# A change to a kernel

A Trainium2 kernel in raw Bass. Each change is traced through the code before it is run; then its result is given, and at the end why.

## The inputs

The reference program's inputs, by name, type and shape:

~~~text
L0_attn_a_hidden_states: float32 [2, 1024, 256]
L0_attn_a_Wq: float32 [256, 256]
L0_attn_a_bq: float32 [256]
L0_attn_a_Wk: float32 [256, 256]
L0_attn_a_bk: float32 [256]
L0_attn_a_Wv: float32 [256, 256]
L0_attn_a_bv: float32 [256]
L0_attn_a_Wo: float32 [256, 256]
L0_attn_a_bo: float32 [256]
L0_attn_b_wq: float32 [256, 256]
L0_attn_b_wk: float32 [256, 64]
L0_attn_b_wv: float32 [256, 64]
L0_attn_b_wo: float32 [256, 256]
L0_ffn_w_gate: float32 [256, 1024]
L0_ffn_w_up: float32 [256, 1024]
L0_ffn_w_down: float32 [1024, 256]
~~~

## The kernel

This version passes the check below. Parts that the changes do not touch are left out, as marked.

~~~python
from contextlib import ExitStack
import concourse.bass as bass
from concourse import mybir
F32 = mybir.dt.float32
BF16 = mybir.dt.bfloat16
F32R = mybir.dt.float32r
ALU = mybir.AluOpType
ACT = mybir.ActivationFunctionType
AX = mybir.AxisListType
P = 128
BATCH, SEQ, D = 2, 1024, 256
TOKENS = BATCH * SEQ
TILES = TOKENS // P
BT = SEQ // P
DK = D // P
HEADS, HD = 32, 8
KV_HEADS = 8
WINDOW = 128
MASK = -10000000000.0
SCALE = 1.0 / float(HD) ** 0.5
EPS = 1e-5
INNER = 1024
BANK = 512
HALF = SEQ // BANK
GH = 4
GPB = HEADS // GH
GROUPS = BATCH * GPB
PARTS = 3
BLOCKS = 6
RUNS = ((0, 3), (3, 2), (5, 1))
ROWS = HD * BLOCKS
PAR = 64
UNITS = HALF * BT
CHUNKS = GH * BT
CPH = CHUNKS // HALF
LAG = 2
TILE_AT = 10
SHIFT = 3
TURN = 5
LEAD = CHUNKS - 2 * SHIFT
PRING = 4
CH = TOKENS // BANK
CT = BANK // P
BAND_AT = 7 * P
AREA = 23552
TWO_ONES = (1.0019378662109375, -1.0058441162109375)
VW = 32
def masked_blocks(unit):
    qh, kt = divmod(unit, BT)
    return [(kind, kt + kind - qh * (BANK // P)) for kind in (0, 1)
            if kt + kind < BT and (kt + kind) // (BANK // P) == qh]
def chunk_of(c):
    qh, r = divmod(c, CPH)
    head, qt = divmod(r, BT // HALF)
    return qh, head, qt
EVENTS = GH * UNITS + 2 * HALF
POOL_BANKS = (6, 0, 1, 7)
def freed_by(a, g):
    return EVENTS * (GROUPS * a + g)
def exp_event(a, g, u, head, ahead=True):
    start = isinstance(g, int) and g == 0 and u < LAG
    return freed_by(a, g) + GH * u + head + start + (u >= LAG) + (u >= BT + LAG) + (u >= TURN) + (
        u >= BT + TURN and ahead)
def turn_event(a, g, qh):
    if qh:
        return freed_by(a, g) + GH * TURN + 1
    if isinstance(g, int) and g == 0:
        return freed_by(a, 0)
    return freed_by(a, g) - EVENTS + GH * (BT + TURN) + 3
def ctx_event(a, g, qh):
    if qh == 0:
        return freed_by(a, g) + GH * (BT + LAG) + 2
    if isinstance(g, int) and g == GROUPS - 1:
        return freed_by(a, GROUPS) - 1
    return freed_by(a, g) + EVENTS + GH * LAG
def share_banks():
    taken = [("ctx", 0, 0), ("turn", 0, 0)]
    freed = {("turn", 0, 0): turn_event(0, 0, 0)}
    for g in range(GROUPS):
# ... lines 80 to 90 left out
        for qh in range(HALF):
            freed["ctx", g, qh] = ctx_event(0, g, qh)
            if g or qh:
                freed["turn", g, qh] = turn_event(0, g, qh)
    order = sorted(freed, key=freed.get)
# ... lines 96 to 106 left out
BANK_OF, NEEDS = share_banks()
MASKED_UNITS = [u for u in range(UNITS) if masked_blocks(u)]
MPG = len(MASKED_UNITS)
def hybrid_kernel(nc, x_in, wq_a, bq_a, wk_a, bk_a, wv_a, bv_a, wo_a, bo_a,
                  wq_b, wk_b, wv_b, wo_b, w_gate, w_up, w_down, out):
    ctx = ExitStack()
    with ctx:
        def sb(name, shape, dt=F32):
            return ctx.enter_context(nc.sbuf_tensor(name, shape, dt))
        def sem(name):
            return ctx.enter_context(nc.semaphore(name))
        def dram(name, shape, dt):
            return nc.dram_tensor(name, shape, dt, kind="Internal").ap()
        q_stacks = dram("q_stacks", (GROUPS, GH, HD, BLOCKS, SEQ), BF16)
        k_stacks = dram("k_stacks", (GROUPS, GH, HD, BLOCKS, SEQ), BF16)
        k_stacks_b = dram("k_stacks_b", (GROUPS, HD, BLOCKS, SEQ), BF16)
        q_stacks_b = dram("q_stacks_b", (GROUPS, GH, HD, BLOCKS, SEQ), BF16)
        max_rows = dram("max_rows", (2, HALF, 2, PARTS, GH // 2 * BANK), BF16)
        ctx_rows = [dram(f"ctx_rows{a}", (GROUPS, GH, VW, SEQ), F32) for a in range(2)]
        inv_rows = [dram(f"inv_rows{a}", (BATCH, HEADS, SEQ), F32) for a in range(2)]
        x = sb("x", [P, TILES, D])
        xn = sb("xn", [P, BT, D])
        band_out = xn[:].rearrange("p (s t) d -> p s (t d)", s=2)
        xnT_at = nc.sbuf_base
# ... lines 131 to 150 left out
        vsb_b = sb("vsb_b", [P, GROUPS, BT, HD])
        mneg = sb("mneg", [P, HALF, CPH])
        mres1 = sb("mres1", [P, HALF, CPH])
        mres2 = sb("mres2", [P, HALF, CPH])
        nought = sb("nought", [P, HALF, CPH])
        mparts = sb("mparts", [P, HALF, 2, PARTS, CPH // 2], BF16)
        k_max_b = sb("k_max_b", [P, 2, BANK], BF16)
        mT = sb("mT", [CPH * PARTS, HALF, P], BF16)
        sums_at = nc.sbuf_base
        sums = sb("sums", [P, BATCH, 2 * P])
        isums = sb("isums", [P, BATCH, 2 * P])
        area_at = nc.sbuf_base
        area = sb("area", [P, AREA])
        def carve(at, shape, dt):
            n = 1
            for size in shape:
                n *= size
            end = at + n * (4 if dt == F32 else 2) // 4
            assert end <= AREA, end
            v = area[:, at:end]
            if dt != F32:
                v = v.bitcast(dt)
            names = "abcd"[:len(shape)]
            return v.rearrange("p (" + " ".join(names) + ") -> p " + " ".join(names),
                               **dict(zip(names, shape))), end
        probs, at = carve(0, [PRING, GH, BANK], F32)
        ctx_sb, at = carve(at, [HALF, BANK], F32)
        k_max, at = carve(at, [2, GH, BANK], BF16)
        k_st_at = at
        k_st, at = carve(at, [2, GH // 2, SEQ], BF16)
        vaug_at = at
        vaug, at = carve(at, [2, BT, GH, VW], F32)
        q_st_at = at
        q_st, at = carve(at, [2, GH // 2, SEQ], BF16)
        at = q_st_at + GH * SEQ
        q_max_at = at
        q_max, at = carve(at, [2, GH, SEQ], BF16)
        q_max_end = at
        hid, at = carve(0, [2, INNER // P, BANK], F32)
        gated, at = carve(at, [2, BANK], F32)
        mag, at = carve(at, [4, BANK], F32)
        wins, at = carve(at, [6, BANK], BF16)
        tally, at = carve(at, [4, BANK], BF16)
        tally2, at = carve(at, [4, BANK], BF16)
        assert at <= q_st_at
        parts_low, at = carve(0, [4, PARTS, SEQ], BF16)
        resid_low, at = carve(at, [2, BANK], F32)
        assert at <= k_st_at
        parts_mid, at = carve(PRING * GH * BANK, [2, PARTS, SEQ], BF16)
        assert at <= k_st_at
        parts_top, at = carve(q_st_at + GH * SEQ // 2, [1, PARTS, SEQ], BF16)
        parts_high, at = carve(q_st_at, [2, PARTS, SEQ], BF16)
        assert at <= q_max_at
        resid = [[resid_low[:, i] for i in range(2)],
                 [wqkvo[i][:].rearrange("p k n -> p (k n)") for i in range(2)]]
        ctxn, at = carve(q_max_at, [2, DK, BANK], F32)
        inv, at = carve(at, [2, DK, BANK], F32)
        assert at <= q_max_end
        xn_b, at = carve(q_max_at + GH * SEQ // 2, [BT, D], F32)
        assert at <= q_max_end
        parts_far, at = carve(q_max_at + GH * SEQ // 2, [1, PARTS, SEQ], BF16)
        parts = ([parts_low[:, i] for i in range(4)] + [parts_high[:, i] for i in range(2)]
                 + [parts_mid[:, i] for i in range(2)] + [parts_top[:, 0], parts_far[:, 0]])
        def over(name, at, shape):
            return nc.alloc_sbuf_tensor_at(name, shape, F32R, offset=at)
        wg_hi = over("wg_hi", vsb_at, [P, DK, INNER // P, P])
        wg_lo = over("wg_lo", vsb_at + 4 * DK * INNER, [P, DK, INNER // P, P])
        CHUNK_BYTES = 4 * DK * BANK
# ... lines 219 to 226 left out
        def xn_of(k, c):
            return xn_b if k == 2 and c >= 2 else xn
        psum = ctx.enter_context(nc.psum_tensor("psum", [P, 8, BANK], F32))
# ... lines 230 to 232 left out
        wf_loaded = sem("wf_loaded")
        bias_loaded = sem("bias_loaded")
        lead_stored = sem("lead_stored")
        stacks_stored = [sem(f"stacks_stored{i}") for i in range(10)]
        max_loaded = [sem(f"max_stack_loaded{i}") for i in range(2)]
        st_loaded = [sem(f"stack_loaded{i}") for i in range(2)]
        mrow_stored = sem("mrow_stored")
        mrow_loaded = sem("mrow_loaded")
        ctx_stored = sem("ctx_stored")
        sums_loaded = sem("sums_loaded")
        inv_stored = sem("inv_stored")
        ctx_loaded = [sem(f"ctx_loaded{i}") for i in range(2)]
        out_stored = sem("out_stored")
        const_ready = sem("const_ready")
        const_step, ones_set, vaug_set = sem("const_step"), sem("ones_set"), sem("vaug_set")
# ... lines 248 to 256 left out
        mT_ready, bank_freed = sem("mT_ready"), sem("bank_freed")
        st_ready, masked, pv_done = (sem(s) for s in ("st_ready", "masked", "pv_done"))
        isums_ready, ctxn_ready, o_ready = sem("isums_ready"), sem("ctxn_ready"), sem("o_ready")
        mask_started, max_started = sem("mask_started"), sem("max_started")
# ... lines 261 to 264 left out
        QUARTERS = [
# ... lines 266 to 268 left out
        PCH = [2 * len(q) for q in QUARTERS]
        PBASE = [0, BATCH * PCH[0]]
        VCH = [BT // 2, 1]
        VBASE = [0, BATCH * VCH[0]]
        def v_bank(a, b, v):
            if a:
                return 7 if b else 4
            return 4 + v if b == 0 and v < V_EARLY else 6 + v % 2
        ORDER = [[(0, 0), (1, 0), (0, 1), (1, 1), (2, 0), (3, 0), (2, 1), (3, 1)],
                 [(0, 0), (1, 0), (2, 0), (0, 1), (1, 1), (2, 1)]]
        def proj_bank(a, b, i):
            if a == 1 and b == 0:
                return 6 + i % 2
            if a == 1:
                return (0, 1, 2, 0, 1, 0)[i]
            return i % 2 if b else i % 4
        def turned_banks(k, c):
            if k == 2 and c == 3:
                return (0, 1)
            if k % 2 and c == 3:
                return (4, 5)
            return (2, 3) if (k == 2 and c == 2) or (k % 2 and c == 0) else (6, 7)
        O_BANKS = [(2, 3), (4, 5), (6, 7), (6, 7)]
        SD = 16 * len(RUNS)
        NQ = [len(q) for q in QUARTERS]
        QBASE = [0, BATCH * NQ[0]]
        w_a = [[wqkvo[0], wqkvo[1], wqkvo[2], wqkvo[3]], [wqo_b[0], wkv_b[0], wkv_b[1], wqo_b[1]]]
        STACK_DMAS = 64
        V_EARLY = 2
        V_CHUNKS = [(1, 5, CPH + 1, CPH + 3, CPH + 5, CPH + 7), (CPH + 3, CPH + 5, CPH + 7, CPH + 8)]
        V_TILES = BT // len(V_CHUNKS[1])
        P_CHUNKS = [range(0, CPH, 2), range(CPH + 2, CPH + 8, 2)]
        P_FIRST = [0, HALF + 1]
        def in_feed(a, g, c):
            return a == 1 and isinstance(g, int) and g == 0 and c < CPH
        def max_bank(a, g, c):
            return 6 if in_feed(a, g, c) else 2 + 2 * (c % 2)
        def turn_bank(a, g, qh):
            return 6 if in_feed(a, g, CPH * qh) else BANK_OF["turn", g, qh]
        SLOT = [0, 1, 2, 3, 0, 1, 2, 3] + [4, 5, 9, 6, 7, 8]
        def stored(slot, pairs):
            return SD * SLOT[:pairs].count(slot)
        def loads(G, buf):
            return STACK_DMAS // 2 * (G - buf) + STACK_DMAS
        block = ctx.enter_context(nc.Block())
        @block.sync
        def _(sp):
            def load_x(c):
                b, half = divmod(c, HALF)
                sp.dma_start(x[:, c * CT:(c + 1) * CT, :],
                             x_in[b, half * BANK:(half + 1) * BANK].rearrange("(t p) d -> p t d", p=P)
                             ).then_inc(x_loaded[c], 16)
# ... lines 321 to 333 left out
            def load_weights_b():
                for w, src in zip((*wqo_b, *wkv_b), (wq_b, wo_b, wk_b, wv_b)):
                    sp.dma_start(w[:], src.rearrange("(k p) n -> p k n", p=P)).then_inc(w_loaded[1], 16)
            def load_dense_weights():
                for w, src in zip(w_raw, (w_gate, w_up)):
                    sp.dma_start(w, src.rearrange("(k p) n -> p k n", p=P)).then_inc(wf_loaded, 16)
                sp.dma_start(wd[:].rearrange("p (h r) n -> p h r n", h=2),
                             w_down.rearrange("(h p r) n -> p h r n", h=2, r=4)).then_inc(wf_loaded, 16)
# ... lines 342 to 358 left out
            def split_whole(a, b, j):
                sp.wait_ge(lo_done, PBASE[a] + b * PCH[a] + ORDER[a].index((j, 1)) + 1)
# ... lines 361 to 378 left out
            def store_first_stacks():
                for j in range(2):
                    split_whole(0, 0, j)
                    store_rows(0, 0, j, 0, GH * HD, lead_stored)
                sp.wait_ge(lead_stored, 2 * SD)
                load_max_stack(0, 0, 0)
                for j in range(2):
                    store_rows(0, 0, j, GH * HD, P, stacks_stored[SLOT[j]])
            def load_max_rows(a, g, buf):
                for row_half in range(2):
                    lo = PAR * row_half
                    qs = (q_stacks, q_stacks_b)[a]
                    sp.dma_start(q_max[lo:lo + ROWS, buf, :, :],
                                 qs[g].rearrange("a d k t -> (d k) a t")).then_inc(max_loaded[buf], 16)
                    keys = slice(row_half * BANK, (row_half + 1) * BANK)
                    if a == 0:
                        sp.dma_start(k_max[lo:lo + ROWS, buf, :, :],
                                     k_stacks[g, :, :, :, keys].rearrange(
                                         "a d k t -> (d k) a t")).then_inc(max_loaded[buf], 16)
                    else:
                        sp.dma_start(k_max_b[lo:lo + ROWS, buf, :],
                                     k_stacks_b[g, :, :, keys].rearrange("d k t -> (d k) t")
                                     ).then_inc(max_loaded[buf], 16)
            def load_st_rows(a, g, buf):
                for par in range(2):
                    lo = PAR * par
                    qs = (q_stacks, q_stacks_b)[a]
                    sp.dma_start(q_st[lo:lo + ROWS, buf, :, :],
                                 qs[g, par::2].rearrange("a d k t -> (d k) a t")).then_inc(st_loaded[buf], 16)
                    if a == 0:
                        sp.dma_start(k_st[lo:lo + ROWS, buf, :, :],
                                     k_stacks[g, par::2].rearrange("a d k t -> (d k) a t")).then_inc(st_loaded[buf], 16)
                    else:
                        sp.dma_start(k_st[lo:lo + ROWS, buf, 0, :],
                                     k_stacks_b[g].rearrange("d k t -> (d k) t")).then_inc(st_loaded[buf], 16)
            def load_max_stack(a, g, buf):
                if not isinstance(g, int) or g >= 2 or a:
                    sp.wait_ge(max_ready, CHUNKS * (GROUPS * a + g - 1))
                load_max_rows(a, g, buf)
            def load_st_stack(a, g, buf):
                if not isinstance(g, int) or g >= 2 or a:
                    sp.wait_ge(st_ready, GH * UNITS * (GROUPS * a + g - 1))
                load_st_rows(a, g, buf)
            def move_max(a, g, buf, qh):
                n = HALF * (GROUPS * a + g) + qh
                sp.wait_ge(bank_freed, turn_event(a, g, qh) + 1)
                if not isinstance(g, int) or n >= 4:
                    sp.wait_ge(mrow_loaded, 32 * (n - 3))
                sp.dma_start(max_rows[buf, qh].rearrange("a c (i t) -> (a c i) t", t=P),
                             mT[:, qh, :]).then_inc(mrow_stored, 16)
                sp.wait_ge(mrow_stored, 16 * (n + 1))
                for par in range(2):
                    lo = PAR * par + ROWS
                    sp.dma_start(q_st[lo:lo + PARTS, buf, :, qh * BANK:(qh + 1) * BANK],
                                 max_rows[buf, qh, par].rearrange("c (i t) -> c i t", i=GH // 2)
                                 ).then_inc(mrow_loaded, 16)
            def store_ctx(a, g, qh):
                sp.wait_ge(bank_freed, ctx_event(a, g, qh) + 1)
                sp.dma_start(ctx_rows[a][g, :, :, qh * BANK:(qh + 1) * BANK], ctx_sb[:, qh, :]).then_inc(ctx_stored, 16)
            def group(a, g, buf, first=False, ahead=2):
                if ahead >= 1:
                    load_st_stack(a, g + 1, 1 - buf)
                else:
                    store_inverses(a, 0)
                if not first:
                    store_ctx(a, g - 1, 1)
                move_max(a, g, buf, 1)
                if ahead == 2:
                    load_max_stack(a, g + 2, buf)
                elif ahead == 1:
                    sp.wait_ge(max_ready, CHUNKS * (GROUPS * a + g + 1))
                    for c in range(HALF):
                        load_ctx(a, c)
                else:
                    sp.wait_ge(max_ready, CHUNKS * GROUPS * (a + 1))
                    sp.wait_ge(inv_stored, 16 * (BATCH * a + 1))
                    for c in range(HALF):
                        load_inv(a, c)
                store_ctx(a, g, 0)
                if ahead >= 1:
                    move_max(a, g + 1, 1 - buf, 0)
            def stored_all(a, batches):
                n = QBASE[a] + batches * NQ[a]
                for i in sorted(set(SLOT[QBASE[a]:n])):
                    sp.wait_ge(stacks_stored[i], stored(i, n))
            def load_sums(a, b):
                sp.dma_start(sums[:, b, :],
                             ctx_rows[a][b * GPB:(b + 1) * GPB, :, HD, :].rearrange(
                                 "g i (s c) -> g i s c", c=2 * P)).then_inc(sums_loaded, 16)
            def store_inverses(a, b):
                sp.wait_ge(isums_ready, BATCH * a + b + 1)
                sp.dma_start(inv_rows[a][b].rearrange("h (s c) -> h s c", c=2 * P),
                             isums[:, b, :]).then_inc(inv_stored, 16)
            def load_ctx(a, c):
                b, qh = divmod(c, HALF)
                for m in range(DK):
                    g0 = b * GPB + m * (GPB // DK)
                    sp.dma_start(ctxn[:, c % 2, m, :],
                                 ctx_rows[a][g0:g0 + GPB // DK, :, 0:HD, qh * BANK:(qh + 1) * BANK]
                                 ).then_inc(ctx_loaded[c % 2], 16)
            def load_inv(a, c):
                b, qh = divmod(c, HALF)
                hs = HEADS // DK
                for m in range(DK):
                    sp.dma_start(inv[:, c % 2, m, :],
                                 inv_rows[a][b, m * hs:(m + 1) * hs, qh * BANK:(qh + 1) * BANK].rearrange(
                                     "h (o t) -> h o t", o=1).to_broadcast((hs, HD, BANK))
                                 ).then_inc(ctx_loaded[c % 2], 16)
            for a in range(2):
# ... lines 488 to 505 left out
                if a == 0:
                    load_weights_b()
                stored_all(a, BATCH)
                with sp.Fori(0, GPB // 2) as i:
                    group(a, 2 * i + 1, 1)
                    group(a, 2 * i + 2, 0)
                sp.wait_ge(ctx_stored, 16 * (HALF * (GROUPS * a + GPB) + 1))
                load_sums(a, 0)
                group(a, GPB + 1, 1)
                group(a, GPB + 2, 0)
                if a == 0:
                    load_dense_weights()
                with sp.Fori(GPB // 2 + 1, (GROUPS - 4) // 2) as i:
                    group(a, 2 * i + 1, 1)
                    group(a, 2 * i + 2, 0)
                group(a, GROUPS - 3, 1)
                group(a, GROUPS - 2, 0, ahead=1)
                group(a, GROUPS - 1, 1, ahead=0)
                store_ctx(a, GROUPS - 1, 1)
                sp.wait_ge(ctx_stored, 16 * HALF * GROUPS * (a + 1))
                load_sums(a, 1)
                store_inverses(a, 1)
                sp.wait_ge(inv_stored, 16 * BATCH * (a + 1))
                for c in (HALF, HALF + 1):
                    sp.wait_ge(o_ready, 8 * a + 2 * (c - 1))
                    load_ctx(a, c)
# ... lines 532 to 539 left out
        def _(pe):
# ... lines 541 to 559 left out
            def project_half(a, b, i):
# ... lines 561 to 572 left out
                for k in range(DK):
                    mm = pe.matmul(psum[0:rows, proj_bank(a, b, i), :], w_a[a][w][:, k, m * P:m * P + rows],
                                   xnT[:, HALF * b + half, k, :],
                                   start=(k == 0), stop=(k == DK - 1))
                mm.then_inc(proj_ready, 1)
            def project_v(a, b, v, tiles=None):
# ... lines 579 to 587 left out
                if n >= 2:
                    pe.wait_ge(v_done, n - 1)
                for t in tiles or range(per):
                    c, tok = divmod(b * SEQ + (v * per + t) * P, BANK)
                    for k in range(DK):
                        mm = pe.matmul(psum[:, v_bank(a, b, v), t * width:(t + 1) * width], xnT[:, c, k, tok:tok + P],
                                       w_a[a][2][:, k, :], start=(k == 0), stop=(k == DK - 1))
                if not tiles or tiles[-1] == per - 1:
                    mm.then_inc(v_ready, 1)
            def max_scores(a, g, buf, c):
                qh, head, qt = chunk_of(c)
                tile, n = qh * (BT // HALF) + qt, CHUNKS * (GROUPS * a + g) + c
                if c == 0:
                    pe.wait_ge(max_loaded[buf], loads(GROUPS * a + g, buf))
                    if in_feed(a, g, c):
                        pe.wait_ge(rest_done, PBASE[1] + PCH[1])
                if not isinstance(g, int) or n >= 2:
                    pe.wait_ge(max_used, n if in_feed(a, g, c) else n - 1)
                for half in (1, 0):
                    lo = PAR * half
                    mm = pe.matmul(psum[:, max_bank(a, g, c) + half, :],
                                   q_max[lo:lo + ROWS, buf, head, tile * P:(tile + 1) * P],
                                   k_max_b[lo:lo + ROWS, buf, :] if a else k_max[lo:lo + ROWS, buf, head, :],
                                   start=True, stop=True)
                mm.then_inc(max_ready, 1)
            def take_bank(a, *user):
                if NEEDS[user] is not None:
                    pe.wait_ge(bank_freed, freed_by(a, 0) + NEEDS[user] + 1)
                elif a:
                    pe.wait_ge(bank_freed, freed_by(a, 0))
            def turn_max(a, g, qh):
                n = HALF * (GROUPS * a + g) + qh
                pe.wait_ge(mparts_ready, n + 1)
                take_bank(a, "turn", g, qh)
                bank = psum[:, turn_bank(a, g, qh), :].bitcast(BF16)
                pe.transpose(bank[0:CPH * PARTS, 0:P], mparts[:, qh].rearrange("p a c i -> p (a c i)"),
                             ident_bf[:]).then_inc(mT_ready, 1)
            def scores(a, g, buf, u, head, ahead):
                qh, kt = divmod(u, BT)
                if head == 0 and u == 0:
                    pe.wait_ge(st_loaded[buf], loads(GROUPS * a + g, buf))
                if head == 0 and kt == 0:
                    pe.wait_ge(mrow_loaded, 32 * (HALF * (GROUPS * a + g) + qh + 1))
                take_bank(a, "exp", g, u, head)
                lo = PAR * (head % 2)
                pe.matmul(psum[:, BANK_OF["exp", g, u, head], :],
                          k_st[lo:lo + ROWS + PARTS, buf, 0 if a else head // 2, kt * P:(kt + 1) * P],
                          q_st[lo:lo + ROWS + PARTS, buf, head // 2, qh * BANK:(qh + 1) * BANK],
                          start=True, stop=True).then_inc(st_ready, 1)
            def times_v(a, g, buf, u, part, ahead):
                qh, kt = divmod(u, BT)
                if part == 0:
                    if a == 1 and u in MASKED_UNITS:
                        pe.wait_ge(masked, MPG * g + MASKED_UNITS.index(u) + 1)
                    else:
                        pe.wait_ge(bank_freed, exp_event(a, g, u, GH - 1, ahead) + 1)
                    if u == 0:
                        pe.wait_ge(vaug_ready, GROUPS * a + g + 1)
                    if kt == 0:
                        take_bank(a, "ctx", g, qh)
                cols = slice(part * BANK // 2, (part + 1) * BANK // 2)
                for head in range(GH):
                    mm = pe.matmul(psum[head * VW:(head + 1) * VW, BANK_OF["ctx", g, qh], cols], vaug[:, buf, kt, head, :],
                                   probs[:, u % PRING, head, cols], start=(kt == 0 and part == 0),
                                   stop=(kt == BT - 1), skip_group_check=True)
                if part == 1:
                    mm.then_inc(pv_done, 1)
            def group(a, g, buf, first=False, ahead=True):
                for u in range(UNITS):
                    if u == TURN:
                        turn_max(a, g, 1)
                    if u == BT + TURN and ahead:
                        turn_max(a, g + 1, 0)
                    if not ahead and TILE_AT <= u < TILE_AT + CT:
                        project_tile(a, u - TILE_AT)
                    v = (u - LAG) % UNITS
                    of = (a, g, buf, v) if u >= LAG else (a, g - 1, 1 - buf, v)
                    for step in range(2):
                        scores(a, g, buf, u, 2 * step, ahead)
                        c = LEAD + 2 * u + step
                        if c < CHUNKS:
                            max_scores(a, g, buf, c)
                        elif ahead:
                            max_scores(a, g + 1, 1 - buf, c - CHUNKS)
                        if u < LAG and first:
                            scores(a, g, buf, u, 2 * step + 1, ahead)
                        else:
                            scores(a, g, buf, u, 2 * step + 1, ahead)
                            times_v(*of, step, ahead or u < LAG)
# ... lines 677 to 689 left out
            def project_out(a, c):
                for t in range(4):
                    project_tile(a, 4 * c + t)
            def gate_up(f, c, h, leading=(), rows=range(4)):
                pe.wait_ge(ln_evac, 2 * (4 * (2 * f + 1) + c) + 2)
                if f == 0 and c == 0 and h == 0:
                    pe.wait_ge(whole_split, 2 * DK)
                pair = ((wg_hi, wg_lo, 0, gate_ready), (wu_hi, wu_lo, 2, up_ready))
                def times_high(w_hi, w_lo, to, r):
                    for part in (w_hi, w_lo):
                        for k in range(DK):
                            pe.matmul(to, part[:, k, 4 * h + r, :], xd_hi[c][:, k, :],
                                      start=(part is w_hi and k == 0), stop=False)
                def times_low(w_hi, to, r, done):
                    for k in range(DK):
                        mm = pe.matmul(to, w_hi[:, k, 4 * h + r, :], xd_lo[c][:, k, :], start=False,
                                       stop=(k == DK - 1))
                    mm.then_inc(done, 1)
# ... lines 708 to 839 left out
        def _(act):
            def norm(k, c):
                n, lo = 4 * k + c, c % 2 * CT
                act.wait_ge(ln_mv, n + 1)
                if n == 0:
                    act.wait_ge(const_ready, 1)
                act.activation(std[:, lo:lo + CT], mv[:, lo:lo + CT, 1], ACT.Sqrt, bias=eps[:]).then_inc(ln_sd, 1)
            def copy_transposed(k, c):
                n = 4 * k + c
                if k == 1 and c == 0:
                    act.wait_ge(whole_split, 2 * DK)
                for tp in range(2):
                    act.wait_ge(ln_tr, 2 * n + tp + 1)
                    to = xd_hi[c] if k % 2 else xnT[:, c]
                    act.copy(to[:, :, 2 * tp * P:(2 * tp + 2) * P].rearrange("p d (t c) -> p d t c", t=2),
                        psum[:, turned_banks(k, c)[tp], :].rearrange("p (t d c) -> p d t c", t=2, d=DK)
                    ).then_inc(ln_evac, 1)
            def high(a, b, i):
# ... lines 858 to 872 left out
                if a == 0:
                    act.activation(dst, psum[0:rows, proj_bank(a, b, i), :], ACT.Identity,
                                   bias=bqk[:, w, m:m + 1]).then_inc(hi_done, 1)
                else:
                    act.copy(dst, psum[0:rows, proj_bank(a, b, i), :]).then_inc(hi_done, 1)
            def middle(a, b, i):
                j, half = ORDER[a][i]
                w, m, rows = QUARTERS[a][j]
                n, s = PBASE[a] + b * PCH[a] + i, QBASE[a] + b * NQ[a] + j
                act.wait_ge(rest_done, n + 1)
                act.copy(parts[SLOT[s]][0:rows, 1, half * BANK:(half + 1) * BANK],
                         resid[a][n % 2][0:rows, :]).then_inc(mid_done, 1)
            def split_step(a, b, i):
                if i < PCH[a]:
                    high(a, b, i)
                if i:
                    middle(a, b, i - 1)
            def exps(a, g, u, ahead, like):
                G = GROUPS * a + g
                if not isinstance(g, int) or UNITS * G + u >= PRING:
                    act.wait_ge(pv_done, UNITS * G + u - PRING + 1)
                for head in range(GH):
                    act.wait_ge(st_ready, GH * (UNITS * G + u) + head + 1)
                    act.activation(probs[:, u % PRING, head, :],
                                   psum[:, BANK_OF["exp", like, u, head], :], ACT.Exp,
                                   scale=SCALE).then_inc(bank_freed, 1)
            def copy_turned(a, g, qh, like):
                n = HALF * (GROUPS * a + g) + qh
                act.wait_ge(mT_ready, n + 1)
                if not isinstance(g, int) or n >= 2:
                    act.wait_ge(mrow_stored, 16 * (n - 1))
                bank = psum[:, turn_bank(a, like, qh), :].bitcast(BF16)
                act.copy(mT[:, qh, :], bank[0:CPH * PARTS, 0:P]).then_inc(bank_freed, 1)
            def copy_ctx(a, g, qh, like):
                n = HALF * (GROUPS * a + g) + qh
                act.wait_ge(pv_done, UNITS * (GROUPS * a + g) + (qh + 1) * BT)
                if not isinstance(g, int) or n >= 2:
                    act.wait_ge(ctx_stored, 16 * (n - 1))
                act.copy(ctx_sb[:, qh, :], psum[:, BANK_OF["ctx", like, qh], :]).then_inc(bank_freed, 1)
            def group(a, g, like, first=False, ahead=True):
                for u in range(UNITS):
                    if u == LAG and not first:
                        copy_ctx(a, g - 1, 1, like - 1)
                    if u == BT + LAG:
                        copy_ctx(a, g, 0, like)
                    if u == TURN:
                        copy_turned(a, g, 1, like)
                    if u == BT + TURN and ahead:
                        copy_turned(a, g + 1, 0, like + 1)
                    if first and a == 0 and 1 <= u <= 2:
                        stacks_out(0, (u + 1,))
                    if first and a == 1 and u == BT:
                        stacks_out(1, range(3))
                    exps(a, g, u, ahead, like)
            def silu_and_size(f, c, h, turned=None):
                if c == 0 and h == 0:
                    act.wait_ge(ctx_stored, 16 * HALF * GROUPS * (f + 1))
                for r in range(5):
                    n = 32 * f + 8 * c + 4 * h + r
                    if r < 4:
                        act.wait_ge(gate_ready, n + 1)
                        if n >= 2:
                            act.wait_ge(hid_done, n - 1)
                        act.activation(gated[:, r % 2, :], psum[:, r % 2, :], ACT.Silu).then_inc(silu_done, 1)
                    if r == 4 and turned:
                        copy_transposed(*turned)
                    if r:
                        act.wait_ge(hid_done, n)
                        if r == 1 and 8 * f + 2 * c + h:
                            act.wait_ge(wins_done, 3 * (8 * f + 2 * c + h))
                        act.activation(mag[:, r - 1, :], hid[:, c % 2, 4 * h + r - 1, :],
                                       ACT.Abs).then_inc(mag_done, 1)
            def stacks_out(a, quarters):
                n = QBASE[a] + BATCH * NQ[a]
                for i in sorted(SLOT[n - NQ[a] + j] for j in quarters):
                    act.wait_ge(stacks_stored[i], stored(i, n))
            def attend(a):
                if a == 0:
                    copy_turned(a, 0, 0, 0)
                    stacks_out(0, range(2))
                group(a, 0, 0, first=True)
                with act.Fori(0, (GROUPS - 2) // 2) as i:
                    group(a, 2 * i + 1, 1)
                    group(a, 2 * i + 2, 2)
                group(a, GROUPS - 1, GROUPS - 1, ahead=False)
                norm(2 * a + 1, 0)
                copy_ctx(a, GROUPS - 1, 1, GROUPS - 1)
# ... lines 960 to 1016 left out
        def _(dve):
# ... lines 1018 to 1034 left out
            def scale(k, c):
                n, lo = 4 * k + c, c % 2 * CT
                dve.wait_ge(ln_sd, n + 1)
                if k == 2 and c == 2:
                    dve.wait_ge(stacks_stored[9], SD)
                dve.reciprocal(rstd[:, lo:lo + CT], std[:, lo:lo + CT]).then_inc(ln_rstd, 1)
                dve.wait_ge(ln_rstd, n + 1)
                for t in range(CT):
                    if n >= 2 and t % 2 == 0:
                        dve.wait_ge(ln_tr, 2 * (n - 2) + t // 2 + 1)
                    dve.tensor_scalar(xn_of(k, c)[:, lo + t, :], x[:, c * CT + t, :], mv[:, lo + t, 0:1],
                                      rstd[:, lo + t:lo + t + 1], ALU.subtract, ALU.mult).then_inc(ln_xn, 1)
            def norm(k, c):
                measure(k, c)
                scale(k, c)
            def residue(k, c):
                for tp in range(2):
                    dve.wait_ge(ln_evac, 2 * (4 * k + c) + tp + 1)
                    cols = slice(2 * tp * P, (2 * tp + 2) * P)
                    dve.tensor_tensor(xd_lo[c][:, :, cols].rearrange("p d (t c) -> p d t c", t=2),
                                      psum[:, turned_banks(k, c)[tp], :].rearrange("p (t d c) -> p d t c", t=2, d=DK),
                                      xd_hi[c][:, :, cols].bitcast(F32).rearrange("p d (t c) -> p d t c", t=2),
                                      ALU.subtract).then_inc(xd_split, 1)
            def split_dense_weights():
                dve.wait_ge(wf_loaded, 48)
                dve.wait_ge(vaug_ready, GROUPS)
                pairs = [(w_raw[i][:, k, :].rearrange("p (h c r) -> p h r c", h=2, r=4),
                          hi[:, k].rearrange("p (h r) c -> p h r c", h=2),
                          lo[:, k].rearrange("p (h r) c -> p h r c", h=2))
                         for i, (hi, lo) in enumerate(((wg_hi, wg_lo), (wu_hi, wu_lo))) for k in range(DK)]
                for whole, hi, lo in pairs:
                    dve.tensor_copy(hi, whole).then_inc(whole_hi, 1)
                for n, (whole, hi, lo) in enumerate(pairs):
                    dve.wait_ge(whole_hi, n + 1)
                    dve.tensor_tensor(lo, whole, hi.bitcast(F32), ALU.subtract).then_inc(whole_split, 1)
            def copy_v(a, b, v):
# ... lines 1071 to 1078 left out
                else:
                    dve.tensor_copy(
                        vsb_b[:, b * GPB:(b + 1) * GPB, :, :].rearrange("p g k c -> p k g c"),
                        bank.rearrange("p (k g c) -> p k g c", k=BT, g=GPB)).then_inc(v_done, 1)
            def rest(a, b, i):
                j, half = ORDER[a][i]
# ... lines 1085 to 1097 left out
            def low(a, b, i):
                j, half = ORDER[a][i]
                w, m, rows = QUARTERS[a][j]
                n, s = PBASE[a] + b * PCH[a] + i, QBASE[a] + b * NQ[a] + j
                dve.wait_ge(mid_done, n + 1)
                dve.tensor_tensor(parts[SLOT[s]][0:rows, 2, half * BANK:(half + 1) * BANK],
                                  resid[a][n % 2][0:rows, :],
                                  parts[SLOT[s]][0:rows, 1, half * BANK:(half + 1) * BANK],
                                  ALU.subtract).then_inc(lo_done, 1)
            def split_step(a, b, i):
                if i < PCH[a]:
                    rest(a, b, i)
                if i and b == 0:
                    low(a, b, i - 1)
            def maxima(a, g, c):
                qh, head, qt = chunk_of(c)
                r = c % CPH
                G = GROUPS * a + g
# ... lines 1116 to 1130 left out
            def group(a, g):
                for c in range(CHUNKS):
                    maxima(a, g + 1, c)
            def invert_sums(a, b):
                dve.wait_ge(sums_loaded, 16 * (BATCH * a + b + 1))
                dve.reciprocal(isums[:, b, :], sums[:, b, :]).then_inc(isums_ready, 1)
            def divide_ctx(a, c):
                dve.wait_ge(ctx_loaded[c % 2], 64 * (2 * a + c // 2 + 1))
                dve.tensor_tensor(ctxn[:, c % 2], ctxn[:, c % 2], inv[:, c % 2], ALU.mult).then_inc(ctxn_ready, 1)
            def add_attention(a, c):
                for pair in range(2):
                    n = 2 * c + pair
                    dve.wait_ge(o_ready, 8 * a + n + 1)
                    xs = x[:, 2 * n:2 * n + 2, :].rearrange("p t d -> p (t d)")
                    dve.tensor_tensor(xs, psum[:, O_BANKS[c][pair], :], xs, ALU.add).then_inc(x_attended, 1)
            def gated_product(f, c, h, r):
                n = 4 * (8 * f + 2 * c + h) + r
                if c >= 2 and h == 0 and r == 0:
                    dve.wait_ge(down_ready, 8 * f + 2 * (c - 1))
                dve.wait_ge(up_ready, n + 1)
                dve.wait_ge(silu_done, n + 1)
                dve.tensor_tensor(hid[:, c % 2, 4 * h + r, :], psum[:, 2 + r % 2, :], gated[:, r % 2, :],
                                  ALU.mult).then_inc(hid_done, 1)
# ... lines 1154 to 1207 left out
            def add_down(f, c, leading=()):
                for pair in range(2):
                    if leading:
                        maxima(1, 0, leading[2 * pair])
                    dve.wait_ge(down_ready, 8 * f + 2 * c + pair + 1)
                    xs = x[:, 4 * c + 2 * pair:4 * c + 2 * pair + 2, :]
                    dve.tensor_tensor(xs, psum[:, 4 + pair, :].rearrange("p (t d) -> p t d", t=2), xs,
                                      ALU.add).then_inc(x_fed, 1)
                    if leading[2 * pair + 1:]:
                        maxima(1, 0, leading[2 * pair + 1])
# ... lines 1218 to 1303 left out
        def _(pool):
# ... lines 1305 to 1312 left out
            def extend_v(a, g, buf):
                G = GROUPS * a + g
                if not isinstance(g, int) or g >= 2:
                    pool.wait_ge(pv_done, UNITS * (G - 1))
                if isinstance(g, int) and g < 2:
                    pool.wait_ge(v_done, VBASE[a] + (g + 1) * VCH[a])
# ... lines 1319 to 1325 left out
            def low(a, b, i):
                j, half = ORDER[a][i]
                w, m, rows = QUARTERS[a][j]
                n, s = PBASE[a] + b * PCH[a] + i, QBASE[a] + b * NQ[a] + j
                pool.wait_ge(mid_done, n + 1)
                pool.tensor_tensor(parts[SLOT[s]][0:rows, 2, half * BANK:(half + 1) * BANK],
                                  resid[a][n % 2][0:rows, :],
                                  parts[SLOT[s]][0:rows, 1, half * BANK:(half + 1) * BANK],
                                  ALU.subtract).then_inc(lo_done, 1)
            def split_max(a, g, qh):
                G = GROUPS * a + g
                n = HALF * G + qh
                pool.wait_ge(max_used, CHUNKS * G + CPH * (qh + 1))
                if not isinstance(g, int) or n >= 2:
                    pool.wait_ge(mT_ready, n - 1)
                def view(t):
                    return t[:, qh, :].rearrange("p (a i) -> p a i", a=2)
# ... lines 1343 to 1354 left out
            def mask_probs(a, g, u, ahead):
                pool.wait_ge(bank_freed, exp_event(a, g, u, GH - 1, ahead) + 1)
                pool.sem_inc(mask_started, 1)
                for kind, tile in masked_blocks(u):
                    v = probs[:, u % PRING, :, tile * P:(tile + 1) * P]
                    if kind == 0:
                        ins = pool.affine_select(out=v, in_=v, compare_op=ALU.is_ge, fill=0.0, base=0,
                                                 pattern=[[0, GH], [-1, P]], channel_multiplier=1)
                    else:
                        ins = pool.affine_select(out=v, in_=v, compare_op=ALU.is_gt, fill=0.0, base=0,
                                                 pattern=[[0, GH], [1, P]], channel_multiplier=-1)
                ins.then_inc(masked, 1)
            def group(a, g, buf, ahead=True):
                for u in range(UNITS):
                    if u == SHIFT:
                        split_max(a, g, 1)
                    if u == BT + SHIFT and ahead:
                        split_max(a, g + 1, 0)
                    if a == 1 and u in MASKED_UNITS:
                        mask_probs(a, g, u, ahead)
                    if u == 6 and ahead:
                        extend_v(a, g + 1, 1 - buf)
            def make_band():
                pool.memset(band[:], MASK).then_inc(const_step, 1)
                pool.wait_ge(const_step, 2)
                pool.affine_select(out=band[:], in_=band[:], compare_op=ALU.is_ge, fill=0.0, base=WINDOW - BAND_AT,
                                   pattern=[[1, 15 * P]], channel_multiplier=-1).then_inc(const_step, 1)
                pool.wait_ge(const_step, 3)
                pool.affine_select(out=band[:], in_=band[:], compare_op=ALU.is_gt, fill=0.0, base=BAND_AT,
                                   pattern=[[-1, 15 * P]], channel_multiplier=1).then_inc(const_step, 1)
# ... lines 1385 to 1412 left out
_INS = ["L0_attn_a_hidden_states", "L0_attn_a_Wq", "L0_attn_a_bq", "L0_attn_a_Wk", "L0_attn_a_bk", "L0_attn_a_Wv",
        "L0_attn_a_bv", "L0_attn_a_Wo", "L0_attn_a_bo", "L0_attn_b_wq", "L0_attn_b_wk", "L0_attn_b_wv",
        "L0_attn_b_wo", "L0_ffn_w_gate", "L0_ffn_w_up", "L0_ffn_w_down"]
_OUTS = [((2, 1024, 256), "float32")]
def kernel(**inputs):
# ... lines 1418 to 1423 left out
    for name in _INS:
        a = _np.ascontiguousarray(inputs[name])
        arrays[f"in_{name}_dram"] = a
        args.append(nc.dram_tensor(f"in_{name}_dram", a.shape, _mybir.dt.from_np(a.dtype), kind="ExternalInput").ap())
    for i, (shape, dtype) in enumerate(_OUTS):
        dt = _mybir.dt.from_np(_np.dtype(dtype))
        args.append(nc.dram_tensor(f"out_{i}_dram", shape, dt, kind="ExternalOutput").ap())
# ... lines 1431 to 1434 left out
~~~

## The check

Each version is built for the chip and then run in the instruction-level simulator with its race detector on. The run must end, and the outputs must be finite and agree with the reference within bounds. A version can fail by a data race, a semaphore race, a deadlock, NaN or inf, wrong values, a read of memory that it has not written, or a refusal by the build. The simulator fills memory that was never written with NaN and refuses most reads of bytes that still belong to an earlier tile.

## Change 1, to the kernel above

~~~diff
--- before.py
+++ after.py
@@ -121,7 +121,6 @@
         k_stacks = dram("k_stacks", (GROUPS, GH, HD, BLOCKS, SEQ), BF16)
         k_stacks_b = dram("k_stacks_b", (GROUPS, HD, BLOCKS, SEQ), BF16)
         q_stacks_b = dram("q_stacks_b", (GROUPS, GH, HD, BLOCKS, SEQ), BF16)
-        max_rows = dram("max_rows", (2, HALF, 2, PARTS, GH // 2 * BANK), BF16)
         ctx_rows = [dram(f"ctx_rows{a}", (GROUPS, GH, VW, SEQ), F32) for a in range(2)]
         inv_rows = [dram(f"inv_rows{a}", (BATCH, HEADS, SEQ), F32) for a in range(2)]
         x = sb("x", [P, TILES, D])
@@ -236,7 +235,6 @@
         stacks_stored = [sem(f"stacks_stored{i}") for i in range(10)]
         max_loaded = [sem(f"max_stack_loaded{i}") for i in range(2)]
         st_loaded = [sem(f"stack_loaded{i}") for i in range(2)]
-        mrow_stored = sem("mrow_stored")
         mrow_loaded = sem("mrow_loaded")
         ctx_stored = sem("ctx_stored")
         sums_loaded = sem("sums_loaded")
@@ -422,16 +420,12 @@
             def move_max(a, g, buf, qh):
                 n = HALF * (GROUPS * a + g) + qh
                 sp.wait_ge(bank_freed, turn_event(a, g, qh) + 1)
-                if not isinstance(g, int) or n >= 4:
-                    sp.wait_ge(mrow_loaded, 32 * (n - 3))
-                sp.dma_start(max_rows[buf, qh].rearrange("a c (i t) -> (a c i) t", t=P),
-                             mT[:, qh, :]).then_inc(mrow_stored, 16)
-                sp.wait_ge(mrow_stored, 16 * (n + 1))
+                if not isinstance(g, int) or n:
+                    sp.wait_ge(mrow_loaded, 32 * n)
                 for par in range(2):
-                    lo = PAR * par + ROWS
+                    lo, rows = PAR * par + ROWS, PARTS * CPH // 2
                     sp.dma_start(q_st[lo:lo + PARTS, buf, :, qh * BANK:(qh + 1) * BANK],
-                                 max_rows[buf, qh, par].rearrange("c (i t) -> c i t", i=GH // 2)
-                                 ).then_inc(mrow_loaded, 16)
+                                 mT[rows * par:rows * (par + 1), qh, :]).then_inc(mrow_loaded, 16)
             def store_ctx(a, g, qh):
                 sp.wait_ge(bank_freed, ctx_event(a, g, qh) + 1)
                 sp.dma_start(ctx_rows[a][g, :, :, qh * BANK:(qh + 1) * BANK], ctx_sb[:, qh, :]).then_inc(ctx_stored, 16)
@@ -900,7 +894,7 @@
                 n = HALF * (GROUPS * a + g) + qh
                 act.wait_ge(mT_ready, n + 1)
                 if not isinstance(g, int) or n >= 2:
-                    act.wait_ge(mrow_stored, 16 * (n - 1))
+                    act.wait_ge(mrow_loaded, 32 * (n - 1))
                 bank = psum[:, turn_bank(a, like, qh), :].bitcast(BF16)
                 act.copy(mT[:, qh, :], bank[0:CPH * PARTS, 0:P]).then_inc(bank_freed, 1)
             def copy_ctx(a, g, qh, like):
~~~

### Trace

1. The hunks in order.
 - Hunk 1 drops the DRAM tensor `max_rows`.
 - Hunk 2 drops the semaphore `mrow_stored`.
 - Hunk 3 rewrites `move_max` on the SP queue. The wait `mrow_loaded >= 32 * (n - 3)` for `n >= 4` becomes `32 * n` for `n` nonzero. The store of `mT` to DRAM and its wait go. Each of the two loads into `q_st[lo:lo + PARTS, buf, :, ...]` now reads `mT[rows * par:rows * (par + 1), qh, :]`.
 - Hunk 4 makes ACT's `copy_turned` wait on `mrow_loaded >= 32 * (n - 1)` in place of `mrow_stored >= 16 * (n - 1)`.

2. Names. In the printed code, `max_rows` and `mrow_stored` were used only in `move_max` and `copy_turned`, and every such use is replaced. Lines 488 to 505 and 960 to 1016 are left out and could only be checked by sight. The inner `rows` is a new local of `move_max` and shadows nothing that function reads.

3. Constants. GH = 4 and BT = 8, so CHUNKS = 32, CPH = 16, and `mT` has 48 partitions, HALF = 2 and P = 128. `rows` = 3 * 16 // 2 = 24. For par 0 the source is partitions 0..23, for par 1 it is 24..47, each [24, 128], or 3072 elements. The destination is [3, 2, 512], also 3072 elements. Both are BF16, so no cast arises on the SP queue.

4. Is the element order kept? Formerly `max_rows[buf, qh]` with shape [2, 3, 1024] was viewed as `(a c i) t` with t = 128, so row r = a*24 + c*8 + i held DRAM offset a*3072 + c*1024 + i*128. The read side took a = par and viewed `c (i t) -> c i t` with i = 2, t = 512. Source row c*8 + i therefore fed destination row c, head slot i // 4, columns (i % 4)*128 onward. Row 13 gives c = 1, i = 5, slot 1, columns 128..255. In the new form, row 13 of the 24 sits at flat position 1664; the destination's flat 1664 is c = 1 (1024), remainder 640, slot 1, column 128. The two agree, and par 1 begins at row 24, which is a = 1. A flat copy moves the same values.

5. Is a transfer whose two sides have different shapes accepted? `store_ctx` sends `ctx_sb[:, qh, :]`, [128, 512], to a [4, 32, 512] DRAM view, so equal shape is not required. The last dims also differ here, 128 against 512, which that example does not cover. The Trainium skill's DMA page has each side described by its own pattern, picks an engine count that divides both outermost sizes (3 divides 24 and 3), and reports DRAM-to-DRAM transfers with the two sides' dims split differently completing byte-exact. Per engine that is 8 reads of 256 bytes against 2 writes of 1024 bytes.

6. The same page warns of an SBUF pattern whose later dim steps whole partitions. As written, the source has its 24 partitions in dim 0 and 128 elements after it. The destination has 3 partitions in dim 0, then a step of SEQ within the partition, then 512 contiguous. Neither written pattern steps partitions later. Whether the builder regroups the source into 3 x 8 partitions to match dims is not shown; this stays as the leftover risk. Start partition 24 or 48 is a DMA address, not an engine lane group, so no quadrant matter applies.

7. Who writes `mT` before the read? `act.copy(mT[:, qh, :], bank[0:CPH * PARTS, 0:P]).then_inc(bank_freed, 1)` covers all 48 partitions and 128 columns. SP holds at `bank_freed >= turn_event(a, g, qh) + 1`, unchanged. The old store read the same bytes behind the same wait, so all 24 rows of each half are written before the DMA is issued.

8. Can ACT overwrite `mT[:, qh]` while the DMA still reads it? Copy n reuses the half of move n - 2. Moves 0..n-2 yield 2*16 each, that is 32*(n - 1). At n = 2 the wait is 32, which is move 0 complete. At n = 17 it is 512, moves 0..15. Could increments of move n - 1 fill that count? Move n - 1 waits `mrow_loaded >= 32 * (n - 1)` before issuing, so nothing beyond 32*(n-1) starts until all earlier loads have landed. The count is exact. The skill's caution about two in-flight DMAs on one semaphore applies within one move only, where every waiter asks for both DMAs' full 32.

9. PE's `pe.wait_ge(mrow_loaded, 32 * (HALF * (GROUPS * a + g) + qh + 1))` asks for moves 0..n. Move n + 1 cannot add before 32*(n+1) is reached, so SP's wait on `mrow_loaded` is tighter than the old one.

10. Is `32 * n` always reachable by SP? In `group`, move (g, 1) is n = 2g + 1 and move (g+1, 0) is n = 2g + 2, in order. GROUPS = 16, so a = 0 ends at n = 31 with `group(a, GROUPS - 1, 1, ahead=0)`, and a = 1 starts at 32. The opening `move_max` of each phase is in left-out lines. Each wait concerns DMAs already issued on SP, which need no further engine action, so no cycle forms. In the loops where `g` is an expression, `not isinstance(g, int)` short-circuits before `n` is tested; g starts at 1, so 32 * n is positive.

11. Could ACT's new wait close a cycle? ACT copy n needs move n - 2's two loads. The old wait needed move n - 2's store. Both are issued in the same `move_max` call; the loads follow only SP waits on earlier loads and on `bank_freed` from copy n - 2, which precedes copy n on ACT. For ACT at g = 1, u = TURN, n = 3 needs move 1. SP runs it in `group(0, 0, ...)` after `load_st_stack(1)` and before its waits for later work. The path stays forward.

12. Does writing `q_st` earlier race with scores of group g - 2? `move_max(a, g + 1, 1 - buf, 0)` follows `load_st_stack(a, g + 1, ...)` on SP, which waits `st_ready >= GH * UNITS * (G)` for group g: all scores through g - 1, the last reader of that buffer. The removed store's wait covered only `mT` traffic and carried no score ordering. The loads write partitions 48..50 and 112..114; the stack loads write 0..47 and 64..111, so they do not overlap.

13. Across phases, n = 32 writes `q_st` buffer 0 after `mrow_loaded >= 1024`. The order against split parts living in that region rests on SP's unseen waits before the stack loads and was never supplied by `mrow_stored`.

14. Weighing. Ordering, counts and data order all close. The riskiest new access is the [24, 128] SBUF read into [3, 2, 512] SBUF: its ordering closes by `sp.wait_ge(bank_freed, turn_event(a, g, qh) + 1)` and ACT's `mrow_loaded` wait, while its shape handling by the builder stays only partly supported. A pass is forecast, with a build refusal as the next likeliest result.

Verdict before the run: it passes the check (chance of passing: 75 in 100).

### Result

The version was refused by the build.

~~~text
ValueError: Unable to balance aps with more than 3 dims for APs area and mT with shapes [3, 2, 4, 128] and [24, 1, 1, 128]; aps [[47104, 3], [1024, 2], [128, 4], [1, 128]] and [[256, 24], [1, 1], [1, 1], [1, 128]]
  line 1425, in kernel: hybrid_kernel(nc, *args)
  line 312, in hybrid_kernel: @block.sync
  line 495, in _: move_max(0, 0, 0, 0)
  line 427, in move_max: sp.dma_start(q_st[lo:lo + PARTS, buf, :, qh * BANK:(qh + 1) * BANK],
~~~

## Trying a fix

The build cannot match the two sides of the new load in `move_max`. Area, which holds `q_st`, has shape [3, 2, 4, 128]: three partitions, two head slots 1024 apart, and 512 columns cut into four runs of 128. `mT` has [24, 1, 1, 128], 24 partitions of one run each. Four dims are needed where three are allowed. The removed `max_rows` buffer did the regrouping. A repair must keep both sides within that limit, without a later SBUF dim that steps partitions, which the Trainium skill's DMA page says mis-addresses. For one chunk `i`, rows `24 * par + 8 * c + i` hold the three parts, so a partition step of 8 gives [3, 128] on both sides. Fourteen pieces need their own count, so that `mrow_loaded` still gains 32 per move.

~~~diff
--- before.py
+++ after.py
@@ -236,4 +236,5 @@
         max_loaded = [sem(f"max_stack_loaded{i}") for i in range(2)]
         st_loaded = [sem(f"stack_loaded{i}") for i in range(2)]
+        mrow_placed = sem("mrow_placed")
         mrow_loaded = sem("mrow_loaded")
         ctx_stored = sem("ctx_stored")
@@ -423,8 +424,16 @@
                 if not isinstance(g, int) or n:
                     sp.wait_ge(mrow_loaded, 32 * n)
-                for par in range(2):
-                    lo, rows = PAR * par + ROWS, PARTS * CPH // 2
-                    sp.dma_start(q_st[lo:lo + PARTS, buf, :, qh * BANK:(qh + 1) * BANK],
-                                 mT[rows * par:rows * (par + 1), qh, :]).then_inc(mrow_loaded, 16)
+                rows, per = PARTS * CPH // 2, CPH // 2
+                for i in range(per):
+                    slot, t = divmod(i, CT)
+                    cols = slice(qh * BANK + t * P, qh * BANK + (t + 1) * P)
+                    last = i == per - 1
+                    if last:
+                        sp.wait_ge(mrow_placed, 32 * (per - 1) * (n + 1))
+                    for par in range(2):
+                        lo = PAR * par + ROWS
+                        sp.dma_start(q_st[lo:lo + PARTS, buf, slot, cols],
+                                     mT[rows * par + i:rows * (par + 1):per, qh, :]
+                                     ).then_inc(mrow_loaded if last else mrow_placed, 16)
             def store_ctx(a, g, qh):
                 sp.wait_ge(bank_freed, ctx_event(a, g, qh) + 1)
~~~

Each load now has equal [3, 128] shapes, so no balancing is needed. The last pair starts only after 224 increments per move on `mrow_placed`, so `mrow_loaded` at 32 per move still covers all sixteen loads for PE and ACT. New risks are the stepped partition slice of `mT`, which no printed line uses on SBUF, and a final count of 14336 on `mrow_placed`. A pass is likelier than not. Chance of passing: 75 in 100.

The patched version failed with a semaphore race.

~~~text
SemaphoreRace: Activation (I-15878) waits for semaphore $126 ctx_stored >= 16, which can be met by SP (I-175) (incremented it to 16) and also by SP (I-240) (incremented it to 32): on hardware the wait may pass after either.
~~~

### A second try, on top of the first

The first fault is gone: the build accepts the loads, and a second fault, hidden until now, shows. ACT's `copy_ctx` at `n` = 2 waits `ctx_stored >= 16`, meaning store 0. Store 1 waits only for `bank_freed` from copy 1, which ACT issues before that wait, so its increment follows neither the wait nor store 0's completion. Nothing here orders store 1's increment after store 0's. Change 1 removed the [48, 128] store of `mT` and SP's wait for it, which lay between those two `store_ctx` calls; behind it on the queue, its completion likely implied store 0's on all sixteen engines. The [3, 128] loads use too few engines for that. A repair must have `store_ctx` wait for all earlier stores, `16 * n`, which covers every later waiter of `ctx_stored`.

~~~diff
--- before.py
+++ after.py
@@ -437,4 +437,7 @@
                                      ).then_inc(mrow_loaded if last else mrow_placed, 16)
             def store_ctx(a, g, qh):
+                n = HALF * (GROUPS * a + g) + qh
+                if not isinstance(g, int) or n:
+                    sp.wait_ge(ctx_stored, 16 * n)
                 sp.wait_ge(bank_freed, ctx_event(a, g, qh) + 1)
                 sp.dma_start(ctx_rows[a][g, :, :, qh * BANK:(qh + 1) * BANK], ctx_sb[:, qh, :]).then_inc(ctx_stored, 16)
~~~

Store n is now issued only after stores 0 to n - 1 have landed, so no increment beyond a waited count can come early. The new wait concerns only DMAs already issued on SP, so it closes no cycle. The stack loads are ordered by `st_ready` and `max_ready`, and the moves by their own counts. What remains is another semaphore in left-out lines that leaned on the removed store's wait. Chance of passing: 80 in 100.

The patched version passed the check.

The last run confirms that the refusal and the race are gone, though not on a chip, and the patch cures both. "A repair must have `store_ctx` wait" is too strong: by the printed lines, one count per half would also do, and would let the two halves' stores overlap, which this wait forbids. "Store 1 waits only for `bank_freed`" leaves out SP's earlier waits on moves and `st_ready`. The DRAM detour stays gone, but two loads become sixteen.

## Why change 1 failed

The first rule comes from the build's message: the last runs of a DMA's two sides are cut to a common length, and each side may then have at most three dims. Before the change, the store into `max_rows` and both loads out of it each had equal shapes on their two sides.

The second rule is for a wait such as ACT's on `ctx_stored`, a count that DMAs raise: an increment that it does not count must be ordered after the wait or after the counted increments. The wait on `mrow_stored` likely gave `ctx_stored` that order.

On a chip. The build refuses this version, so no program exists and nothing reaches a chip.

The trace in hindsight. Step 5 went wrong, and step 6 left the question open. Step 5 leaned on `store_ctx`, [128, 512] into [4, 32, 512], where the last dims are equal and no run is cut. It noted that 128 against 512 was not covered, then filled the gap with the skill's account of how a DMA is spread over engines, which describes the DMA after a build and not how the builder pairs two patterns. It also misread that page: the DRAM-to-DRAM transfers with the two sides' dims split differently are listed there among the runs over the descriptor limit, which timed out, and not among those that completed byte-exact. Step 6 did not cut the destination's 512 by 128, which gives the fourth dim.

Step 12 was too narrow: it said that the removed store's wait "covered only `mT` traffic". The first try's race on `ctx_stored` shows an order that was lost with that wait, so step 14's "Ordering, counts and data order all close" fails too. No step looked at `ctx_stored`.

The passing kernel pointed to the shape fault. `max_rows[buf, qh, par].rearrange("c (i t) -> c i t", i=GH // 2)` gave the load a source of [3, 2, 512], equal to the destination, and the DRAM store took the 128-long rows separately. The limit of 3 is not printed in the code. Step 14 did name a build refusal as the next likeliest result. The row mapping of step 4 holds: the patched version uses the same rows and passes.

To carry over. When a DMA that went through DRAM in two steps is merged into one, write both sides as step and count pairs, cut their last runs to a common length, and count the dims of each side. A strided slice such as 512 columns from each of two slots 1024 apart cannot merge and costs a dim. When a DMA and its wait are removed, also check the counts of other DMAs on that queue, which may have leaned on that wait.
